# A change to a kernel

A Trainium2 kernel in raw Bass for eight cores. Each change is traced through the code before it is run; then its result is given, and at the end why.

## The inputs

The reference program's inputs, by name, type and shape, before any split over the cores:

~~~text
L0_attn_x: float32 [8, 2048, 2048]
L0_attn_Wi: float32 [128, 2048]
L0_attn_Wo: float32 [2048, 128]
L0_attn_A_log: float32 [128, 16]
L0_attn_Wb: float32 [16, 128]
L0_attn_Wc: float32 [16, 128]
L0_attn_Wdt: float32 [128, 128]
L0_attn_b_dt: float32 [128]
L0_attn_Wg: float32 [128, 2048]
L0_ffn_w_norm: float32 [2048]
L0_ffn_w_gv: float32 [16384, 2048]
L0_ffn_w_out: float32 [2048, 8192]
~~~

## The kernel

This version passes the check below. Parts that the changes do not touch are left out, as marked.

~~~python
import contextlib
import itertools
import numpy as np
import concourse.bass as bass
import concourse.mybir as mybir
from concourse.bass_utils import run_bass_kernel_spmd
F32 = mybir.dt.float32
BF16 = mybir.dt.bfloat16
FP8 = mybir.dt.float8e4
FP16 = mybir.dt.float16
ALU = mybir.AluOpType
AF = mybir.ActivationFunctionType
AX = mybir.AxisListType
S = 2048
D = 2048
NSC = 128
KST = 16
H = 8192
TS = 512
NTS = S // TS
DC = D // 128
HC = H // 128
NT = S // 128
# ... lines 24 to 30 stand in the diff
NU = 2
NQS = 10
NW = 3
NSET = 2 * HC
GATE, VAL = 1, 0
PB, PD, PC, PA = range(4)
CH = (("P1", PA, "A11", "B11", True), ("P7", PD, "S3", "T3", True),
      ("P2", PB, "A12", "B21", True), ("P6", PA, "S2", "T2", False),
      ("P4", PD, "A22", "T4", False), ("P3", PC, "S4", "B22", True),
      ("P5", PA, "S1", "T1", False))
OX = (("P1", PA, "A11", "B11"), ("P7", PD, "S3", "T3"), ("P2", PB, "A12", "B21"),
      ("P4", PD, "A22", "T4"), ("P6", PA, "S2", "T2"), ("P3", PC, "S4", "B22"),
      ("P5", PA, "S1", "T1"))
FOLD = ((PA, 0, 0), (PD, 3, 1), (PB, 0, 2), (PD, 2, 3), (PA, 2, 4), (PC, 1, 5), (PA, 1, 6),
        (PA, 3, 6))
FOLD_PREV = {2: 0, 4: 3, 6: 5, 7: 1}
FOLD_END = (2, 4, 6, 7)
UOP = ("A11", "A21", "S3", "A12", "A22", "S1", "S2", "S4")
URUN = {"A11": 0, "S3": 1, "A12": 2, "A22": 3, "S2": 4, "S4": 5, "S1": 6}
WROW = {"B11": 0, "B22": 1, "B21": 2, "B12": 3, "T1": 4, "T2": 5, "T4": 6, "T3": 7}
NRUN = 32
NPAIR = 16
NUS = 11
AOP = {"A11": 0, "A12": 1, "A22": 2, "S1": 3, "S2": 4, "S3": 5, "S4": 6}
SUM, SSQ, MU, MU2, VAR, SD, RS, V1, V2, SD2, RI, GM, HM, RH, SR, SUMB = range(16)
def n_sign(jp, h, i):
    p = (0, 2, 1, 3)[i] if jp == 0 else i
    return 4 * (2 * jp + (h == VAL)) + p + 1
def n_wsum(jp, h, name):
    return 4 * (2 * jp + (h == VAL)) + {"S3": 1, "S1": 2, "S2": 3, "S4": 4}[name]
def n_prod(n, name):
    order = ("P1", "P2", "P7", "P6", "P4", "P3", "P5") if n == 0 else tuple(c[0] for c in CH)
    return 7 * n + order.index(name) + 1
def n_snap(n, name):
    return 4 * n + ("p1", "p7", "u2", "u4").index(name) + 1
def n_gate(n, v):
    return 2 * (n // 2) + v + 1
def front_loads():
    seq = [("wi",), ("wg",)] + [("xq", 0, c) for c in range(4)] + [("wo",)]
    g = [0]
    def act(n=1):
        for _ in range(n):
            if g[0] < 2 * HC - 2:
                seq.append(("act", g[0]))
                g[0] += 1
    def dve(keep=False):
        if g[0] < 2 * HC - (0 if keep else 2):
            seq.append(("keep" if keep else "dve", g[0]))
            g[0] += 1
    act(2)
    for t in range(NSTEP + 22):
        q, k = divmod(t, KST)
        if t < NSTEP and q + 1 < NTS and k in (1, 3, 5, 7):
            seq.append(("xq", q + 1, (k - 1) // 2))
        act(2 if t < NSTEP and t % 4 == 3 else 1)
        if t >= NSTEP + 8:
            dve()
    for _ in range(NTS):
        dve()
        act()
    while g[0] < 2 * HC - 2:
        act()
        dve()
    dve(True)
    dve(True)
    return seq
ABS_SETS = 44
def out_jobs(n):
    if n == ABS_SETS - 2:
        return 2 * HC - 6 * (ABS_SETS // 2 - 1)
    if n % 2:
        return 1 if n < ABS_SETS - 2 or n in (61, 77, 93, 109, 117) else 0
    if n >= NSET - 2:
        return 0
    return 5 if n < ABS_SETS else 3
WPASS = [int(c) for c in "00101010101010010101010101010111"]
def wpair(M):
    p = WPASS[M]
    return p, WPASS[:M].count(p)
def has_base(i):
# ... lines 111 to 134 left out
    return plan
UNIT_RUNS = [0, 0, 0, 3, 3, 3, 2, 3, 3, 2, 3, 3, 2, 3, 2]
def unit_range(r):
    a = sum(UNIT_RUNS[:r])
    return range(a, a + (UNIT_RUNS[r] if r < len(UNIT_RUNS) else 0))
def opair(G):
    return G if G < 8 else (G - 9) % 8
def n_om(r, x):
    return 7 * r + x + 1
def n_cb(r, k):
    return 8 * r + k + 1
def ulist(m):
    G, l = divmod(m, 8)
    return 2 * opair(G) + (l // 2) % 2, 4 * (G // 8) + 2 * (l // 4) + l % 2
def ustage(m):
    return m if m < 5 else (m - 5) % 3
def uturn(m):
    return 1 if m < 5 else (m - 5) // 3 + 1 + (ustage(m) < 3)
def n_ra(m):
    return m // 2 + 1
def n_rd(m):
    return (m + 1) // 2
def wslot(dp, x):
    return (0, 1, 2, 4, 5, 6, 3)[x] if dp == 0 else 7 + x
def half_loads():
    seq, o = [], 0
    for n in range(NSET):
        jp, s = divmod(n, 4)
        if n == 0:
            seq += [("gv", 0, VAL, i) for i in (0, 2, 1, 3)]
        if s in (1, 3) and jp + 1 < HC // 2:
            seq += [("gv", jp + 1, GATE if s == 1 else VAL, i) for i in range(4)]
        for i in range(out_jobs(n)):
            seq.append(("out", o))
            o += 1
    return seq
G_TILES = [(j, h) for j in range(2, HC) for h in (1, 0)] + [(0, 0), (1, 0), (0, 1), (1, 1)]
def build_program():
    nc = bass.Bass("TRN2", target_bir_lowering=False)
    st = contextlib.ExitStack()
    def din(name, shape):
        return nc.dram_tensor(name, shape, F32, kind="ExternalInput").ap()
    xq = din("xq", [NTS, 4, 128, 4 * TS])
    xn = din("xn", [NT, 128, D])
    wiT = din("wiT", [128, DC * NSC])
    wgT = din("wgT", [128, DC * NSC])
    wdtT = din("wdtT", [NSC, NSC])
    wbT = din("wbT", [NSC, KST])
    wcT = din("wcT", [NSC, KST])
    woT = din("woT", [NSC, D])
    alog = din("alog", [NSC, KST])
    bdt = din("bdt", [NSC, 1])
    wnrep = din("wnrep", [1, D])
    wgvt = din("wgvt", [HC, 2, 128, DC * 128])
    woutT = din("woutT", [HC, 128, D])
    out = nc.dram_tensor("out", [NT, 128, D], F32, kind="ExternalOutput").ap()
    u_sp = nc.dram_tensor("u_sp", [NT, HC // 2, 128, 256], F32, kind="Internal").ap()
    y_sp = nc.dram_tensor("y_sp", [NSC, S], F32, kind="Internal").ap()
    wo_sp = nc.dram_tensor("wo_sp", [NSC, D], BF16, kind="Internal").ap()
    qo_sp = nc.dram_tensor("qo_sp", [2, 8, 2, 128, 16, 256], BF16, kind="Internal").ap()
    r_sp = nc.dram_tensor("r_sp", [8, 2, 128, 4 * TS], F32, kind="Internal").ap()
    def sb(stack, name, shape, dt, side="left"):
        return stack.enter_context(nc.sbuf_tensor(name, shape, dt, side=side))
    def ps(stack, name, shape, dt=F32):
        return stack.enter_context(nc.psum_tensor(name, shape, dt))
    onesf = sb(st, "onesf", [128, 128], F32)
    identf = sb(st, "identf", [128, 128], F32)
    identb = sb(st, "identb", [128, 128], BF16)
    magn = sb(st, "magn", [128, 1], F32)
    magp = sb(st, "magp", [128, 1], F32)
    epsc = sb(st, "epsc", [128, 1], F32)
    nega = sb(st, "nega", [NSC, KST], F32)
    bdt_s = sb(st, "bdt_s", [NSC, 1], F32)
    accg = sb(st, "accg", [128, 2 * HC], F32)
    acco = sb(st, "acco", [128, 2 * HC], F32)
    red2 = sb(st, "red2", [128, 2], F32)
    wsc = sb(st, "wsc", [128, 8], F32)
    st1 = sb(st, "st1", [128, 16 * NT], F32)
    hcl = sb(st, "hcl", [128, NT], F32)
    c1c = sb(st, "c1c", [128, NT], F32)
# ... lines 215 to 223 stand in the diff
    wi_s = sb(sB, "wi_s", [128, DC * NSC], BF16, "right")
    wg_s = sb(sB, "wg_s", [128, DC * NSC], BF16, "right")
    wdt_s = sb(sB, "wdt_s", [NSC, NSC], BF16, "right")
    wdt_f = sb(sB, "wdt_f", [NSC, NSC], F32, "right")
    wbc_f = sb(sB, "wbc_f", [NSC, 2 * KST], F32, "right")
    wbc_b = sb(sB, "wbc_b", [NSC, 2 * KST], BF16, "right")
    alog_s = sb(sB, "alog_s", [NSC, KST], F32, "right")
    carry = sb(sB, "carry", [NSC, KST], F32, "right")
    zbf = sb(sB, "zbf", [NSC, 2 * TS], BF16, "right")
    gsil = sb(sB, "gsil", [NSC, 2 * TS], F32, "right")
    dt_s = sb(sB, "dt_s", [NSC, 2 * TS], F32, "right")
    w_s = sb(sB, "w_s", [NSC, 2 * TS], F32, "right")
    sp2 = sb(sB, "sp2", [NSC, TS], F32, "right")
    ak = sb(sB, "ak", [NSC, 3 * TS], F32, "right")
    uk = sb(sB, "uk", [NSC, 2 * TS], F32, "right")
    stk = sb(sB, "stk", [NSC, 2 * TS], F32, "right")
    pk = sb(sB, "pk", [NSC, 2 * TS], F32, "right")
    yf = sb(sB, "yf", [NSC, TS], F32, "right")
# ... lines 242 to 248 stand in the diff
    c1b = sb(sQ, "c1b", [128, S], F32, "right")
    sA.close()
    Tb = sb(sQ, "Tb", [128, 3 * 8 * TS], FP16, "right")
    sA = contextlib.ExitStack()
    dg = sb(sA, "dg", [128, 2 * TS], F32)
    sA.close()
    sR.close()
    sF = contextlib.ExitStack()
    wop = sb(sF, "wop", [128, NW * 7 * 1024], FP8)
    wa21 = sb(sF, "wa21", [128, 1024], FP8)
    sn = sb(sF, "sn", [128, 4 * TS], F32)
    sg = sb(sF, "sg", [128, 4 * TS], F32)
    Mx = sb(sF, "Mx", [128, S], F32)
    ub = sb(sF, "ub", [128, NU * 2 * TS], F32)
    qs = sb(sF, "qs", [128, NQS * 1024], FP8)
    sF.close()
    s2 = contextlib.ExitStack()
    lt1 = sb(s2, "lt1", [128, 4 * TS], F32)
    wqF = sb(s2, "wqF", [128, 6 * 16 * TS], FP8)
    lt0 = sb(s2, "lt0", [128, 4 * TS], F32)
    s2.close()
    sQ.close()
    pA = contextlib.ExitStack()
    pz = ps(pA, "pz", [NSC, TS])
    pg = ps(pA, "pg", [NSC, TS])
    pb = ps(pA, "pb", [NSC, TS])
    pc = ps(pA, "pc", [NSC, TS])
    py = ps(pA, "py", [NSC, TS])
    pwo = ps(pA, "pwo", [128, 2 * TS])
    ptr = ps(pA, "ptr", [128, D // 2], BF16)
    pA.close()
    pF = contextlib.ExitStack()
    pvg = ps(pF, "pvg", [128, 8 * TS])
    pF.close()
    def sem(name):
        return st.enter_context(nc.semaphore(name))
    s_small, s_wn, s_ysp, s_y0 = sem("small"), sem("wn"), sem("ysp"), sem("y0")
    s_const, s_vconst, s_wdt, s_nega0, s_nega = (sem(n) for n in (
        "const", "vconst", "wdt", "nega0", "nega"))
    rfull = [sem(f"rfull{i}") for i in range(RING)]
    rfree = [sem(f"rfree{i}") for i in range(RING)]
    xfull = [sem(f"xfull{i}") for i in range(NX)]
    s_zg, s_zb, s_gs, s_dtm, s_ln, s_dt, s_w = (sem(n) for n in (
        "zg", "zb", "gs", "dtm", "ln", "dt", "w"))
    s_ak, s_uk, s_st, s_p, s_pb, s_pc, s_yacc, s_cy = (sem(n) for n in (
        "ak", "uk", "st", "p", "pb", "pc", "yacc", "cy"))
    s_yf, s_ybf, s_pwo, s_add, s_sq, s_var, s_v2, s_rt, s_rnd, s_qb, s_ptr, s_q1 = (
        sem(n) for n in ("yf", "ybf", "pwo", "add", "sq", "var", "v2", "rt", "rnd", "qb", "ptr",
                         "q1"))
    s_T, s_dg, s_cm, s_c1, s_red, s_tot, s_mean = (sem(n) for n in (
        "T", "dg", "cm", "c1", "red", "tot", "mean"))
    s_act, s_dve, s_pool = sem("act"), sem("dve"), sem("pool")
    hfull = [sem(f"hfull{i}") for i in range(NHALF)]
    s_ts, s_tsd, s_sign, s_wsum, s_oabs, s_qo, s_so = (sem(n) for n in (
        "ts", "tsd", "sign", "wsum", "oabs", "qo", "so"))
    ufree = [sem(f"us{i}") for i in range(NU)]
    ofree = [sem(f"os{i}") for i in range(NQS)]
    s_tw, s_wnp, s_wnc = sem("tw"), sem("wnp"), sem("wnc")
    s_pr, s_sn, s_x, s_yc, s_g, s_silu, s_u, s_ua, s_mx0, s_mx = (sem(n) for n in (
        "pr", "sn", "x", "yc", "g", "silu", "u", "ua", "mx0", "mx"))
    s_ored, s_otot, s_ord = sem("ored"), sem("otot"), sem("ord")
    wfull = [sem(f"wf{i}") for i in range(14)]
    ust = [sem(f"ust{i}") for i in range(5)]
    ltin = [sem(f"lnt{i}") for i in range(2)]
    rin = [sem(f"rin{i}") for i in range(3)]
    rout = [sem(f"rout{i}") for i in range(2)]
    outd = [sem(f"out{i}") for i in range(3)]
    uin = [sem(f"uin{i}") for i in range(2)]
    uout = [sem(f"uout{i}") for i in range(2)]
    s_y0b, s_wo2, s_om, s_cb, s_yl, s_mu, s_q2d, s_us, s_tu, s_sq2, s_xl, s_last = (sem(n) for n in (
        "y0b", "wo2", "om", "cb", "yl", "mu", "q2d", "us", "tu", "sq2", "xl", "last"))
# ... lines 320 to 326 stand in the diff
    R0 = -(len(FL) - 2) % RING
    def rslot(m):
        return (R0 + m) % RING
    def rturn(m):
        return (m - (rslot(m) - R0) % RING) // RING + 1
    HL = half_loads()
    HM_ = {what: m for m, what in enumerate(HL)}
    def hslot(m):
        return (4 + m) % NHALF
    def hturn(m):
        return (m - (hslot(m) - 4) % NHALF) // NHALF + 1
    def hap(m):
        return ring[:, hslot(m) * 1024:(hslot(m) + 1) * 1024]
    def col(kind, i, n=1):
        return st1[:, kind * NT + i:kind * NT + i + n]
    def half(buf, q):
        return buf[:, (q % 2) * TS:(q % 2 + 1) * TS]
    def akb(t):
        return ak[:, (t % 3) * TS:(t % 3 + 1) * TS]
    def rs(i):
        return res[:, (i % NX) * D:(i % NX + 1) * D]
    def qbi(i):
        return qb[:, (i % 2) * D:(i % 2 + 1) * D]
    xbf = q1[:].bitcast(BF16)
    def xb(q, c):
        return xbf[:, (q * DC + 4 * c) * TS:(q * DC + 4 * c + 4) * TS]
    T_OF = (Ta, Tb)
    def bop(p, name):
        B = lambda kh, q: q1[:, ((2 * p + q) * DC + 8 * kh) * TS:
                             ((2 * p + q) * DC + 8 * kh + 8) * TS]
        if name[0] == "T" and name != "T4":
            i = int(name[1]) - 1
            return T_OF[p][:, i * 8 * TS:(i + 1) * 8 * TS]
        return {"B11": B(0, 0), "B12": B(0, 1), "T4": B(0, 1), "B21": B(1, 0),
                "B22": B(1, 1)}[name]
    def n_T(p, name):
        return 4 * p + {"T3": 1, "T1": 2, "T2": 3, "T4": 4}[name]
    def aop(jp, h, name):
        c = ((2 * jp + (h == VAL)) % NW * 7 + AOP[name]) * 1024
        return wop[:, c:c + 1024]
    def wsrc(jp, h, i):
        return wgvt[2 * jp + i // 2, h][:, (i % 2) * 1024:(i % 2 + 1) * 1024]
    def osrc(i):
        return woutT[i // 2][:, (i % 2) * 1024:(i % 2 + 1) * 1024]
    def tsrc(i):
        (p, c), k = wpair(i // 4), i % 4
        h = k in (1, 3)
        return woutT[32 * p + c + (16 if k in (1, 2) else 0)][:, h * 1024:(h + 1) * 1024]
    def qsl(i):
        return qs[:, (i % NQS) * 1024:(i % NQS + 1) * 1024]
    def n_wfree(jp, h):
        if h == GATE:
            return n_prod(4 * (jp - 2) + 3, "P5") if jp >= 2 else 0
        return n_prod(4 * (jp - 1) + 2, "P5") if jp >= 1 else 0
    def bank(h, b):
        c = ((0 if h == GATE else 4) + b) * TS
        return pvg[:, c:c + TS]
    def bank2(h, b):
        c = ((0 if h == GATE else 4) + b) * TS
        return pvg[:, c:c + 2 * TS]
    def snap_of(i):
        return sn[:, i * TS:(i + 1) * TS]
    def two(buf, v):
        return buf[:, 2 * v * TS:(2 * v + 2) * TS]
    def ubm(m):
        return ub[:, (m % NU) * 2 * TS:(m % NU + 1) * 2 * TS]
    def four(ap):
        return ap.rearrange("p (j t w) -> p j t w", j=2, t=4)
    def quarter(n, v):
        return 2 * ((n // 2) % 2) + v
    s2b = c1b
    yr, wo2 = ring[:, 3072:4096].bitcast(BF16), ring[:, 4096:5120].bitcast(BF16)
    lt2 = ring[:, 3072:5120]
    ta32 = Ta[:, 0:4 * D].bitcast(F32)
    dg2 = ta32[:, D:2 * D]
    wst = Ta[:, 6144:8192].bitcast(FP8)
    q18 = q1[:].bitcast(FP8)
    uslots = [Ta[:, 8192:10240], Ta[:, 10240:12288], Tb[:, 8192:10240], Tb[:, 10240:12288],
              Tb[:, 4096:6144], Tb[:, 6144:8192], Tb[:, 0:2048], Tb[:, 2048:4096],
              Ta[:, 0:2048], Ta[:, 4096:6144], Ta[:, 2048:4096]]
    def uop(G, name):
        return uslots[(8 * G + UOP.index(name)) % NUS]
    def wop2(i):
        o, i = (q18, i) if i < 8 else (wqF, i - 8)
        return o[:, i * 8192:(i + 1) * 8192]
    def stc(m):
        k = ustage(m)
        return ring[:, k * 1024:(k + 1) * 1024] if k < 3 else q1[
            :, 12288 + (k - 3) * 2048:12288 + (k - 2) * 2048].bitcast(F32)
    def lts(r):
        return ((lt0[:], lt1[:])[r % 2] if r < 16 else (lt0[:], lt1[:], lt2)[(r - 16) % 3])
    def ltb(r, b):
        return lts(r)[:, b * TS:(b + 1) * TS]
    def obank(r, b):
        return bank(GATE if r % 2 == 0 else VAL, b)
    def rbank(k, b):
        return bank(GATE, ((PB, PD), (PB, PC))[k][b])
    def unit_bank(t):
        return wst[:, (t % 2) * 2048:(t % 2 + 1) * 2048]
    def n_us(G, name):
        return 4 * G + {"S3": 1, "S1": 2, "S2": 3, "S4": 4}[name]
    def round_wait(e, m):
        e.wait_ge(s_q2, n_ra(m))
        if m >= 1:
            e.wait_ge(s_q2d, n_rd(m))
    def slot_wait(e, G, k):
        idx = 8 * G + k
        if idx >= NUS:
            g, name = (idx - NUS) // 8, UOP[(idx - NUS) % 8]
            if name == "A21":
                e.wait_ge(s_us, 4 * g + 2)
            else:
                e.wait_ge(s_om, n_om(2 * g + 1, URUN[name]))
        elif idx < 2:
            e.wait_ge(s_pr, n_prod(NSET - 3, "P5"))
        elif idx < 8:
            e.wait_ge(s_pr, n_prod(NSET - 1, ("P7", "P6", "P5")[idx // 2 - 1]))
        elif idx == 9:
            e.wait_ge(s_rows, 4)
        else:
            e.wait_ge(s_yr, 1 if idx == 8 else 2)
    def wn_bank(c):
        return (pwo[:, 0:TS], pwo[:, TS:2 * TS], pb[:], pc[:])[c]
    def tile_step(t):
        now = divmod(t - 16, 8) if 16 <= t < 16 + NT * 4 else (None, None)
        old = divmod(t - 24, 8) if t >= 24 and (t - 24) % 8 < 6 and (t - 24) // 8 < NT // 2 else (
            None, None)
        return now, old
    LASTS = NSTEP + 22
    def sp_program(e):
        src = {"wi": lambda w: wiT, "wg": lambda w: wgT, "wo": lambda w: woT,
               "xq": lambda w: xq[w[1], w[2]]}
        for m, what in enumerate(FL):
            if rturn(m) > 1:
                e.wait_ge(rfree[rslot(m)], rturn(m) - 1)
            e.dma_start(out=rap[rslot(m)], in_=src[what[0]](what) if what[0] in src
                        else wgvt[G_TILES[what[1]]]).then_inc(rfull[rslot(m)], 16)
        for m, what in enumerate(HL):
            if 1 <= m <= 4:
                e.wait_ge(s_sign, n_sign(0, GATE, hslot(m)))
            elif m > 4:
                half_free(e, HL[m - NHALF])
            half_load(e, m, what)
        for m in range(len(HL) - NHALF, len(HL)):
            half_free(e, HL[m])
        for i in range(NU):
            e.wait_ge(ufree[i], 16 * sum(m % NU == i for m in range(HC)))
        for m in range(3):
            load_u(e, m)
        e.dma_start(out=wo2, in_=wo_sp).then_inc(s_wo2, 16)
        for i in range(118, 128):
            e.wait_ge(ofree[i % NQS], 16 * n_all(i))
        load_x(e, 0)
        e.wait_ge(s_pr, n_prod(NSET - 3, "P5"))
        load_w(e, 0, 0, 0)
        e.dma_start(out=ta32[:, 0:1024], in_=y_sp[:, 0:1024]).then_inc(s_y0, 16)
        load_w(e, 0, 0, 1)
        for m in (3, 4):
            load_u(e, m)
        load_w(e, 0, 0, 2)
        e.dma_start(out=ta32[:, 1024:2048], in_=y_sp[:, 1024:2048]).then_inc(s_y0b, 16)
        e.wait_ge(s_pr, n_prod(NSET - 1, "P1"))
        load_w(e, 0, 0, 3)
        e.wait_ge(s_pr, n_prod(NSET - 1, "P2"))
        load_w(e, 0, 0, 4)
        for m in range(5, 8):
            load_u(e, m)
        e.wait_ge(s_pr, n_prod(NSET - 1, "P4"))
        load_w(e, 0, 0, 5)
        round_wait(e, 4)
        load_w(e, 0, 0, 6)
        e.wait_ge(s_pr, n_prod(NSET - 1, "P3"))
        load_w(e, 0, 1, 0)
        e.wait_ge(s_pr, n_prod(NSET - 1, "P5"))
        load_x(e, 1)
        load_w(e, 0, 1, 1)
        e.wait_ge(s_x, NSET)
        e.wait_ge(s_yc, NSET)
        load_w(e, 0, 1, 2)
        load_u(e, 8)
        e.wait_ge(s_mx, NSET)
        load_w(e, 0, 1, 3)
        load_u(e, 9)
        e.wait_ge(s_tr2, 2)
        load_w(e, 0, 1, 4)
        e.wait_ge(s_ua, NSET)
        for i in range(NU):
            e.wait_ge(ufree[i], 16 * sum(m % NU == i for m in range(NSET)))
        load_w(e, 0, 1, 5)
        load_w(e, 0, 1, 6)
        load_u(e, 10)
        for m in (11, 12):
            load_u(e, m)
        load_x(e, 2)
        for m in range(13, 19):
            load_u(e, m)
        load_u(e, 19)
        load_x(e, 3)
        for m in range(20, 23):
            load_u(e, m)
        for r in range(3, 14):
            load_u(e, 4 * r + 11)
            load_u(e, 4 * r + 12)
            load_x(e, r + 1)
            load_u(e, 4 * r + 13)
            load_u(e, 4 * r + 14)
        load_u(e, 67)
        w_again(e, 14, 0)
        load_u(e, 68)
        w_again(e, 14, 1)
        load_x(e, 15)
        w_again(e, 14, 2)
        load_u(e, 69)
        w_again(e, 14, 3)
        load_u(e, 70)
        w_again(e, 14, 4)
        w_again(e, 14, 5)
        load_u(e, 71)
        w_again(e, 14, 6)
        load_u(e, 72)
        w_again(e, 15, 0)
        load_u(e, 73)
        w_again(e, 15, 1)
        load_u(e, 74)
# ... lines 551 to 620 left out
    def pe_program(e):
        def zg_mm(q, c):
            m = FM[("xq", q, c)]
            e.wait_ge(rfree[rslot(m)], rturn(m))
            if c == 0:
                if q == 0:
                    e.wait_ge(rfree[rslot(1)], rturn(1))
# ... lines 628 to 646 left out
        def wo_mm(i, h):
# ... lines 648 to 650 left out
            if i == 0 and h == 0:
                m = FM[("wo",)]
                e.wait_ge(rfree[rslot(m)], rturn(m))
# ... lines 654 to 660 left out
        def trans(i, h):
# ... lines 662 to 665 left out
            for k in range(8):
                r = e.transpose(ptr[:, k * 128:(k + 1) * 128],
                                qbi(i)[:, (8 * h + k) * 128:(8 * h + k + 1) * 128], identb[:])
            r.then_inc(s_ptr, 1)
# ... lines 670 to 683 left out
        for t in range(LASTS):
# ... lines 685 to 701 left out
            (g, s), (go, so) = tile_step(t)
# ... lines 703 to 712 left out
            if go is not None:
                a, b = 2 * go, 2 * go + 1
                if 1 <= so < 5:
                    trans(*((a, 0), (a, 1), (b, 0), (b, 1))[so - 1])
# ... lines 717 to 858 left out
    def dve_program(e):
# ... lines 860 to 868 left out
        def cast(what, o):
            m = FM[what]
            e.wait_ge(rfull[rslot(m)], 16 * rturn(m))
            e.tensor_copy(out=o, in_=rap[rslot(m)]).then_inc(rfree[rslot(m)], 1)
        def abs_tile(kind):
# ... lines 874 to 878 left out
            e.wait_ge(rfull[rslot(m)], 16 * rturn(m))
            r = e.tensor_reduce(out=accg[:, i:i + 1], in_=rap[rslot(m)], axis=AX.X, op=ALU.add,
                                apply_absolute_value=True)
            if kind == "dve":
                r.then_inc(rfree[rslot(m)], 1)
            else:
                keep_n.append(mark(r))
        g_order = [(m, w[1]) for m, w in enumerate(FL) if w[0] in ("dve", "keep")]
# ... lines 887 to 943 left out
        def add_res(i, h):
            r = rs(i)[:, h * 1024:(h + 1) * 1024]
# ... lines 946 to 950 left out
        def mean(i0):
# ... lines 952 to 954 left out
            done(e.tensor_scalar_mul(out=c(MU), in0=c(SUM), scalar1=1.0 / D))
            done(e.tensor_mul(out=c(MU2), in0=c(MU), in1=c(MU)))
        def stats(i0):
            c = lambda k: col(k, i0, 2)
            e.wait_ge(s_sq, i0 + 2)
            e.scalar_tensor_tensor(out=c(VAR), in0=c(SSQ), scalar=1.0 / D, in1=c(MU2),
# ... lines 961 to 968 left out
        def g_of(i):
            if i == 0:
                e.wait_ge(s_wnc, 4)
            e.wait_ge(s_sq, i + 1)
            done(e.scalar_tensor_tensor(out=rs(i), in0=rs(i), scalar=col(MU, i), in1=wnb[:],
                                        op0=ALU.subtract, op1=ALU.mult))
            g_marks[i] = mark(e.tensor_reduce(out=col(GM, i), in_=rs(i), axis=AX.X, op=ALU.max,
# ... lines 976 to 987 left out
        def round_up(i):
            e.tensor_scalar(out=rs(i), in0=rs(i), scalar1=col(SR, i), scalar2=MAGIC, op0=ALU.mult,
# ... lines 990 to 1007 left out
        for t in range(LASTS):
# ... lines 1009 to 1013 left out
            (g, s), (go, so) = tile_step(t)
# ... lines 1015 to 1035 left out
            if go is not None and so == 0:
                round_up(2 * go + 1)
# ... lines 1038 to 1066 left out
        last_act = max(m for m, w in enumerate(FL) if w[0] == "act")
        e.wait_ge(rfree[rslot(last_act)], rturn(last_act))
# ... lines 1069 to 1071 left out
        done(e.tensor_scalar(out=wsc[:, 0:1], in0=pwo[:, 0:1], scalar1=1.0 / (2 * H * D),
# ... lines 1073 to 1136 left out
        def mean_out():
            e.wait_ge(s_otot, 1)
            e.tensor_scalar(out=wsc[:, 3:4], in0=bank(GATE, PC)[:, 0:1], scalar1=1.0 / (H * D),
# ... lines 1140 to 1259 left out
        def ln_stats(G):
# ... lines 1261 to 1266 left out
            done(e.tensor_scalar_mul(out=c(MU), in0=c(SUM), scalar1=1.0 / D))
# ... lines 1268 to 1272 left out
            e.scalar_tensor_tensor(out=c(VAR), in0=c(SSQ), scalar=1.0 / D, in1=c(MU2),
# ... lines 1274 to 1284 left out
        for i in (0, 2):
            a = ring[:, i * 1024:(i + 1) * 1024]
# ... lines 1287 to 1414 left out
            fold(r, 0)
            if ahead:
                mul(m + 2)
            if r >= 18 and r % 2 == 0:
                ln_stats(G - 1)
            fold(r, 1)
            for t in itertools.islice(todo, 1):
                unit(t)
            if r >= 18 and r % 2 == 0:
                ln_out(G - 1)
            fold(r, 2)
            if ahead:
                mul(m + 3)
                round_here(m + 3)
            fold(r, 3)
            for t in itertools.islice(todo, 1):
                unit(t)
            if ahead and r % 2:
                usum(G + 1, "S1")
                usum(G + 1, "S2")
            elif ahead:
                usum(G + 1, "S3")
            fold(r, 4)
            if ahead and r % 2:
                usum(G + 1, "S4")
            fold(r, 5)
            for t in todo:
                unit(t)
            fold(r, 6)
            if r >= 16:
                fold(r, 7)
        ln_stats(NPAIR - 1)
        ln_out(NPAIR - 1)
    def act_program(e):
        n_chain = [0]
        def done(r):
            n_chain[0] += 1
            r.then_inc(s_act, 1)
            e.wait_ge(s_act, n_chain[0])
        g_order = [(m, w[1]) for m, w in enumerate(FL) if w[0] == "act"]
        g_next = [0]
        def abs_tile(n=1):
            for _ in range(n):
                if g_next[0] >= len(g_order):
                    return
                m, i = g_order[g_next[0]]
                g_next[0] += 1
                e.wait_ge(rfull[rslot(m)], 16 * rturn(m))
                e.activation(out=rap[rslot(m)], in_=rap[rslot(m)], func=AF.Abs,
                             accum_out=accg[:, i:i + 1]).then_inc(rfree[rslot(m)], 1)
        def xload(i):
            if i < NT:
                e.dma_start(out=rs(i), in_=xn[i]).then_inc(xfull[i % NX], 16)
        def zg_out(q):
            e.wait_ge(s_zg, q + 1)
            if q >= 2:
                e.wait_ge(s_pc, 16 * (q - 1))
            e.copy(out=half(zbf, q), in_=pz[:]).then_inc(s_zb, 1)
            if q >= 2:
                e.wait_ge(s_yf, q - 1)
            e.activation(out=half(gsil, q), in_=pg[:], func=AF.Silu).then_inc(s_gs, 1)
        def softplus(q):
            d = half(dt_s, q)
            e.wait_ge(s_dtm, q + 1)
            if q == 0:
                e.wait_ge(s_small, 80)
            if q >= 2:
                e.wait_ge(s_ak, 16 * (q - 1))
            e.activation(out=d, in_=pg[:], func=AF.Relu, bias=bdt_s[:])
            if q >= 1:
                e.wait_ge(s_dt, q)
            done(e.activation(out=sp2[:], in_=pg[:], func=AF.Abs, bias=bdt_s[:]))
            r = e.activation(out=sp2[:], in_=sp2[:], func=AF.Exp, scale=-1.0)
            if q == 0:
                n_chain[0] += 1
                r.then_inc(s_act, 1)
                e.activation(out=nega[:], in_=alog_s[:], func=AF.Exp).then_inc(s_nega0, 1)
                e.wait_ge(s_act, n_chain[0])
            else:
                done(r)
# ... lines 1495 to 1503 stand in the diff
            e.wait_ge(s_v2 if k else s_var, i0 // 2 + 1)
            if i0 == 0 and k == 0:
                e.wait_ge(s_vconst, 4)
            e.activation(out=c(SD2 if k else SD), in_=c(V2 if k else VAR), func=AF.Sqrt,
                         bias=epsc[:]).then_inc(s_rt, 1)
        def round_down(i):
            e.wait_ge(s_rnd, i + 1)
            if i >= 2:
                e.wait_ge(s_ptr, 2 * (i - 2) + 2)
            e.activation(out=qbi(i), in_=rs(i), func=AF.Identity, bias=magn[:]).then_inc(s_qb, 1)
        def trans_out(i, h):
            ts, c0 = i // 4, (i % 4) * 128
            o = q1[:, (ts * DC + 8 * h) * TS:(ts * DC + 8 * h + 8) * TS].rearrange(
                "p (k w) -> p k w", k=8)[:, :, c0:c0 + 128]
            e.wait_ge(s_ptr, 2 * i + h + 1)
            e.copy(out=o, in_=ptr.ap().rearrange("p (k w) -> p k w", k=8)).then_inc(s_q1, 1)
        for i in range(NX):
            xload(i)
        e.wait_ge(s_wnp, 4)
        for c in range(4):
            e.copy(out=wnb[:, c * TS:(c + 1) * TS], in_=wn_bank(c)).then_inc(s_wnc, 1)
        zg_out(0)
        softplus(0)
        abs_tile(2)
        for t in range(LASTS):
            q, k = divmod(t, KST)
            if t < NSTEP and q + 1 < NTS:
                if k == 10:
                    zg_out(q + 1)
                elif k == 11:
                    softplus(q + 1)
            abs_tile(2 if t < NSTEP and t % 4 == 3 else 1)
            (g, s), (go, so) = tile_step(t)
            if g is not None:
                if s == 6:
                    root(2 * g, 0)
                elif s == 7:
                    root(2 * g, 1)
                elif s == 2:
                    square(2 * g)
                elif s == 4:
                    square(2 * g + 1)
            if go is not None:
                a, b = 2 * go, 2 * go + 1
                if so < 2:
                    round_down(a + so)
                    e.wait_ge(s_qb, a + so + 1)
                    xload(a + so + NX)
                else:
                    trans_out(*((a, 0), (a, 1), (b, 0), (b, 1))[so - 2])
        for b in range(NTS):
            abs_tile(1)
            if b == 0:
                e.wait_ge(s_yacc, NSTEP)
                e.wait_ge(s_ysp, 16 * (NTS + 1))
            e.wait_ge(s_cm, b + 1)
            e.copy(out=c1b[:, b * TS:(b + 1) * TS], in_=(pb, pc)[b % 2][:]).then_inc(s_c1, 1)
        while g_next[0] < len(g_order):
            abs_tile(1)
        e.wait_ge(s_mean, 1)
        def sign(jp, h, i, a):
            o = aop(jp, h, ("A11", "A12", None, "A22")[i]) if i != 2 else wa21[:]
            if i == 2 and (jp, h) != (0, GATE):
                e.wait_ge(s_wsum, n_wsum(jp, h, "S1") - 4)
            if i == 0 and n_wfree(jp, h):
                e.wait_ge(s_pr, n_wfree(jp, h))
            e.activation(out=o, in_=a, func=AF.Sign, bias=magn[:], saturate=False).then_inc(
                s_sign, 1)
        n_scaled = [2]
        def tern(jp, h, i):
            n_scaled[0] += 1
            e.wait_ge(s_ts, n_scaled[0])
            sign(jp, h, i, hap(HM_[("gv", jp, h, i)]))
        def abs_out(i):
            m = HM_[("out", i)]
            e.wait_ge(hfull[hslot(m)], 16 * hturn(m))
            e.activation(out=hap(m), in_=hap(m), func=AF.Abs,
                         accum_out=acco[:, i:i + 1]).then_inc(s_oabs, 1)
        def store_base(i):
            (p, c), k = wpair(i // 4), i % 4
            e.wait_ge(s_qo, i + 1)
            e.dma_start(out=qo_sp[p, k, :, :, c, :].rearrange("d p w -> p d w"),
                        in_=qsl(i).bitcast(BF16).rearrange("p (d w) -> p d w", d=2)).then_inc(
                            ofree[i % NQS], 16)
        def store_sums(M):
            z = wpair(M)[1]
            for n, k in enumerate((0, 3, 1, 2)):
                i = 4 * M + k
                e.wait_ge(s_tw, 4 * z + n + 1)
                e.dma_start(out=qo_sp[0, 4 + k, :, :, z, :].rearrange("d p w -> p d w"),
                            in_=qsl(i).bitcast(BF16).rearrange("p (d w) -> p d w", d=2)).then_inc(
                                ofree[i % NQS], 16)
        def tern_out(i):
            m = HM_[("out", 2 * HC + i)]
            e.wait_ge(hfull[hslot(m)], 16 * hturn(m))
            if i == 0:
                e.wait_ge(s_so, 1)
            r = e.activation(out=hap(m), in_=hap(m), func=AF.Identity, scale=wsc[:, 4:5],
                             bias=magp[:])
            n_chain[0] += 1
            r.then_inc(s_act, 1)
            if i >= 1 and has_base(i - 1):
                store_base(i - 1)
            if i >= 9 and (i - 9) % 4 == 0 and WPASS[(i - 9) // 4] == 0:
                store_sums((i - 9) // 4)
            e.wait_ge(s_act, n_chain[0])
            if i >= NQS:
                e.wait_ge(ofree[i % NQS], 16 * n_before(i))
            e.activation(out=qsl(i), in_=hap(m), func=AF.Sign, bias=magn[:],
                         saturate=False).then_inc(s_qo, 1)
        SN = {"p1": (0, "P1", PA), "u2": (1, "P6", PA), "u4": (2, "P5", PA), "p7": (3, "P7", PD)}
        def snap(n, name):
            i, prod, b = SN[name]
            e.wait_ge(s_pr, n_prod(n, prod))
            if n >= 1:
                e.wait_ge(s_x if i < 2 else s_yc, n)
            e.copy(out=snap_of(i), in_=bank(1 - n % 2, b)).then_inc(s_sn, 1)
        def through(n, v):
            h, m, q = 1 - n % 2, 2 * (n // 2) + v, quarter(n, v)
            if h == GATE:
                e.wait_ge(s_g, n_gate(n, v))
                e.activation(out=two(sg, v), in_=two(sg, v), func=AF.Silu).then_inc(s_silu, 1)
            else:
                e.wait_ge(s_u, m + 1)
                e.dma_start(out=u_sp[4 * q:4 * q + 4, n // 4].rearrange("t p w -> p t w"),
# ... lines 1629 to 1647 left out
        for x, i in enumerate((0, 2, 1, 3)):
# ... lines 1649 to 1652 left out
            sign(0, GATE, i, ring[:, i * 1024:(i + 1) * 1024])
# ... lines 1654 to 1697 left out
        def squares(r, k):
# ... lines 1699 to 1707 left out
            e.activation(out=wst[:, 0:1024].bitcast(BF16), in_=ltb(r, blk), func=AF.Square,
# ... lines 1709 to 1751 left out
    def pool_program(e):
# ... lines 1753 to 1763 left out
        e.wait_ge(rfree[rslot(m)], rturn(m))
# ... lines 1765 to 1777 left out
        for t in range(LASTS):
            q, k = divmod(t, KST)
            if t < NSTEP and q + 1 < NTS and k in (1, 3, 5, 7):
                c = (k - 1) // 2
                m = FM[("xq", q + 1, c)]
                e.wait_ge(rfull[rslot(m)], 16 * rturn(m))
                e.tensor_copy(out=xb(q + 1, c), in_=rap[rslot(m)]).then_inc(rfree[rslot(m)], 1)
# ... lines 1785 to 1797 left out
        for i in (1, 3):
            scale(ring[:, i * 1024:(i + 1) * 1024])
# ... lines 1800 to 1845 left out
    st.close()
    return nc
def kernel(L0_attn_x, L0_attn_Wi, L0_attn_Wo, L0_attn_A_log, L0_attn_Wb,
# ... lines 1849 to 1856 left out
    shared = {
# ... lines 1858 to 1860 left out
        "wnrep": f(a(L0_ffn_w_norm).reshape(1, D)),
        "wgvt": f(W4.transpose(1, 0, 4, 3, 2).reshape(HC, 2, 128, DC * 128)),
        "woutT": f(a(L0_ffn_w_out).T.reshape(HC, 128, D)),
# ... lines 1864 to 1866 left out
    for b in range(B):
# ... lines 1868 to 1870 left out
        m["xn"] = f(x[b]).reshape(NT, 128, D)
        in_maps.append(m)
    res = run_bass_kernel_spmd(nc, in_maps, core_ids=list(range(B)))
    out = np.empty((B, S, D), np.float32)
    for b in range(B):
        out[b] = np.asarray(res.results[b]["out"]).reshape(S, D)
    return out
~~~

## The check

Each version is built for the chip and then run in the instruction-level simulator with its race detector on. The run must end, and the outputs must be finite and agree with the reference within bounds. A version can fail by a data race, a semaphore race, a deadlock, NaN or inf, wrong values, a read of memory that it has not written, or a refusal by the build. The simulator fills memory that was never written with NaN and refuses most reads of bytes that still belong to an earlier tile. The race detector takes semaphore waits and drains, with what follows from them, as order. Queue order serves between TensorE's matmuls and transposes, except in the row-tile case below; on another engine it does not order a compute instruction's write after an earlier compute instruction's read, whatever the distance. It also counts as data races, when nothing orders them, two engines on one PSUM bank and 32-partition quadrant, reads included; two matmuls from different row tiles of one tiling mode into one bank and quadrant; and two Pool instructions in which different Q7 cores both read or both write the same 16 partitions, the cores being counted from each operand's start partition. A wait on an engine's compute instruction covers its earlier compute instructions. Most reads of SBUF or PSUM bytes last written under another tensor's name are refused, padding included.

## Change 1, to the kernel above

~~~diff
--- before.py
+++ after.py
@@ -24,7 +24,7 @@
 EPS = 1e-5
 QB = 127.0
 MAGIC = 12582912.0
-RING = 4
+RING = 5
 NX = 4
 NSTEP = NTS * KST
 NHALF = 5
@@ -215,9 +215,12 @@
     c2c = sb(st, "c2c", [128, NT], F32)
     sQ = contextlib.ExitStack()
     q1 = sb(sQ, "q1", [128, NTS * DC * TS], FP16)
+    sW = contextlib.ExitStack()
+    ringw = sb(sW, "ringw", [128, RING * 2048], F32)
+    sW.close()
     ring = sb(sQ, "ring", [128, NHALF * 1024], F32)
     sR = contextlib.ExitStack()
-    ringb = sb(sR, "ringb", [128, 2 * 2048], F32)
+    ringb = sb(sR, "ringb", [128, RING * 2048 - NHALF * 1024], F32)
     sA = contextlib.ExitStack()
     sB = contextlib.ExitStack()
     wo_s = sb(sA, "wo_s", [NSC, D], BF16)
@@ -242,7 +245,6 @@
     ybf = sb(sA, "ybf", [NSC, 2 * TS], BF16)
     res = sb(sA, "res", [128, NX * D], F32)
     qb = sb(sA, "qb", [128, 2 * D], BF16)
-    sqj = sb(sA, "sqj", [128, D], BF16)
     wnb = sb(sA, "wnb", [128, D], F32)
     sB.close()
     Ta = sb(sQ, "Ta", [128, 3 * 8 * TS], FP16, "right")
@@ -320,7 +322,7 @@
     s_tr2, s_red2, s_dgs, s_rows, s_s2b, s_yr = (sem(n) for n in (
         "tr2", "red2", "dgs", "rows", "s2b", "yr"))
     s_q2, s_var2, s_sd2, s_fin = (sem(n) for n in ("q2", "var2", "sd2", "fin"))
-    rap = [ring[:, 0:2048], ring[:, 2048:4096], ringb[:, 0:2048], ringb[:, 2048:4096]]
+    rap = [ringw[:, i * 2048:(i + 1) * 2048] for i in range(RING)]
     FL = front_loads()
     FM = {what[:2] if what[0] in ("act", "dve", "keep") else what: m
           for m, what in enumerate(FL)}
@@ -1495,9 +1497,9 @@
             e.activation(out=sp2[:], in_=sp2[:], func=AF.Ln, bias=1.0).then_inc(s_ln, 1)
         def square(i):
             e.wait_ge(s_add, 2 * i + 2)
-            if i >= 1:
-                e.wait_ge(s_sq, i)
-            e.activation(out=sqj[:], in_=rs(i), func=AF.Square,
+            if i >= 2:
+                e.wait_ge(s_ptr, 2 * (i - 2) + 2)
+            e.activation(out=qbi(i), in_=rs(i), func=AF.Square,
                          accum_out=col(SSQ, i)).then_inc(s_sq, 1)
         def root(i0, k):
             c = lambda kind: col(kind, i0, 2)
~~~

### Trace

**Step 1. The hunks in order.**
- `RING = 5`: alters `R0`, `rslot`, `rturn`, and the `rfull` and `rfree` lists.
- `ringw` is a new [128, 10240] F32 tensor. It is opened and closed before `ring`, so `ring` and `ringb` lie over its bytes. `ringb` grows from 4096 to 5120 columns.
- `sqj` (D BF16 columns, 4 KiB) is removed.
- `rap` becomes five slices of `ringw`.
- `square(i)`: the junk output moves from `sqj` to `qbi(i)`. The wait `s_sq >= i` goes, and `s_ptr >= 2 * (i - 2) + 2` comes for i >= 2.

**Step 2. Space.** `ringb` grows by 1024 F32 columns, 4096 bytes. `sqj` returned 2048 × 2 = 4096 bytes. While `sA` is open the sum is unchanged. After `sA.close()`, `ringb` still carries the extra 4 KiB beside `Tb`, but the `sA` buffers, 32 KiB of `res` among them, are gone. `ringw` needs 40 KiB, the same as `ring` plus `ringb`. Space closes.

**Step 3. Slots and turns.** `front_loads` gives 7 entries at the head and 12 later `xq` entries. Acts: 2, then 86 trips with 16 doubled, which is 104. `dve` for t = 72..85 gives 14. The NTS loop adds 4 + 4, which reaches 126. Two keeps follow. So `len(FL)` = 7 + 12 + 128 = 147 and `R0 = -145 % 5 = 0`. Slot is m % 5 and turn is m // 5 + 1: m = 0 has turn 1, m = 73 has slot 3 and turn 15, m = 146 has slot 1 and turn 30. SP waits `rfree >= turn - 1`. The keeps m = 145 and 146 fall in slots 0 and 1. The arithmetic is consistent, and an extra slot only lets SP run further ahead.

**Step 4. Is `qbi(i)` a legal output for the square?** It is [128, 2048] BF16 in SBUF, the shape and dtype of `sqj`, written by ScalarE. Legal.

**Step 5. Does the new write to `qbi(i)` have order against its readers?** `qbi(i)` shares a half with `qbi(i - 2)`. The readers of that half are PE's transposes in `trans(i - 2, 0)` and `trans(i - 2, 1)`, each of which ends with `r.then_inc(s_ptr, 1)`. After both, `s_ptr` is 2 * (i - 2) + 2. The wait names exactly that count, so the write after read is ordered. The later `round_down(i)` writes the same half behind `s_rnd`. `stats` waits on `s_sq` on the way there, so that pair is ordered too. As a data order the wait is right.

**Step 6. Can the new wait be met where it stands in ACT's program?** Take the first trip with i >= 2. `tile_step(26)` gives now = divmod(10, 8) = (1, 2) and old = divmod(2, 8) = (0, 2). In ACT's loop at t = 26 the `g` branch runs first: `elif s == 2: square(2 * g)`, which is `square(2)`. It waits for `s_ptr >= 2`. Only after it does the `go` branch run `trans_out(*((a, 0), ...)[so - 2])`, which is `trans_out(0, 0)`. At t = 24 and 25 ACT ran `round_down(0)` and `round_down(1)`, so no `trans_out` has been issued yet.

On PE, `trans(a, 0)` comes at so = 1 and `trans(a, 1)` at so = 2. `s_ptr` reaches 1 with `trans(0, 0)` and 2 only with `trans(0, 1)`.

Both halves transpose into `ptr[:, k * 128:(k + 1) * 128]` for k = 0..7, the same 1024 BF16 columns whatever h is. `ptr` is 2 KiB, one bank; the seven other banks are `pz`, `pg`, `pb`, `pc`, `py` and two for `pwo`. So `trans(0, 1)` overwrites everything `trans_out(0, 0)` reads.

**Step 7. Does `trans(0, 1)` wait for `trans_out(0, 0)`?** The opening lines of `trans` are left out. The printed lines still settle the need: one bank, written whole by each call and read whole by ACT's `e.copy(out=o, in_=ptr.ap()...)`, whose only signal is `then_inc(s_q1, 1)`. The Trainium skill's PSUM page says that two engines on one bank and quadrant at once collide, and that such accesses must be guarded by semaphore. The starting version passes a detector that counts this, so PE must take order from that copy, or from something later on ACT, before `trans(0, 1)`.

The circle is then:
- ACT stands at `square(2)` until `s_ptr >= 2`.
- `s_ptr` gets its second increment from `trans(0, 1)`.
- `trans(0, 1)` waits for the release of `ptr` by `trans_out(0, 0)`.
- `trans_out(0, 0)` is behind `square(2)` in ACT's in-order program.

Nothing else increments `s_ptr`. ScalarE is strict FIFO by the skill, so `trans_out(0, 0)` cannot overtake. The removed wait `s_sq >= 1` depended only on ACT's own `square(0)` and closed no such circle.

**Step 8. The odd square and later trips.** `square(3)` at s = 4, t = 28, would need `s_ptr >= 4`, which is `trans(1, 1)`. ACT's `trans_out(1, 0)` stands in the same step after it, so it has the same shape. The middle trip g = 4, t = 50 repeats it: `square(8)` needs 14, while `trans_out(6, 0)` follows. None is reached, because t = 26 already stops.

**Step 9. The half loads over the new slot 2.** `hslot(0)` = 4, so half load 0 writes `ring[:, 4096:5120]`. These bytes are now the first half of `rap[2]`. SP issues it with no printed wait for m = 0; the body of `half_load` is left out. The last front load in slot 2 is m = 142, an act tile. SP's last wait before then is `rfree[1] >= 29`, the DVE tile m = 141, and before it the act tile m = 140. Neither orders ACT's read and in-place write of m = 142. On the printed lines this is a data race, but it comes at the end of the front.

**Step 10. The kept tiles.** m = 145 and 146 are loaded under the name `ringw`. `scale(ring[:, i * 1024:...])` and `sign(0, GATE, i, ring[:, ...])` then take the same bytes under the name `ring`. Before, `rap[0]` and `rap[1]` were slices of `ring`. That is a refused read, later still, behind `s_mean`.

**Step 11. Weighing.** Three faults stand. The circle at t = 26 holds on every schedule and comes first. It stops ACT, then PE and DVE, and SP starves on `rfree`, so the unordered half load and the refused read are never reached. The forecast is a deadlock between `square(2)` and `trans_out(0, 0)` through `ptr`. The part not printed is PE's wait on `s_q1`, which the single bank makes necessary.

Verdict before the run: it deadlocks (chance of passing: 2 in 100).

### Result

The version deadlocked.

~~~text
DeadlockException: Deadlock detected!
simulate(): machine quiescent with 5 timeline(s) still parked — deadlock:
  Core 0: PE waits for ACT, ACT waits for PE.
  Core 0: PE is stuck at I-349 (EventSemaphore, just before kernel.py:669): q1 (Sem149) is 0 and must be >= 1. ACT I-19597 (TensorCopy, kernel.py:1521) would add 1, but comes 3 instructions after I-19594, where ACT is stuck; 31 more instructions would add to it.
  Core 0: ACT is stuck at I-19594 (EventSemaphore, just before kernel.py:1502): ptr (Sem148) is 1 and must be >= 2. PE I-357 (Matmult, kernel.py:669) would add 1, but comes 8 instructions after I-349, where PE is stuck; 30 more instructions would add to it.
  Core 0: DVE is stuck at I-13794 (EventSemaphore, just before kernel.py:915): pb (Sem134) is 29 and must be >= 30. PE I-359 (Matmult, kernel.py:647) would add 1, but comes 10 instructions after I-349, where PE is stuck; 34 more instructions would add to it.
  Core 0: SP is stuck at I-25619 (EventSemaphore, just before kernel.py:464): rfree0 (Sem114) is 10 and must be >= 11. PL I-24725 (TensorCopy, kernel.py:1786) would add 1, but comes 22 instructions after I-24703, where PL is stuck; 18 more instructions would add to it.
  Core 0: PL is stuck at I-24703 (EventSemaphore, just before kernel.py:1776): dt (Sem128) is 2 and must be >= 3. DVE I-13817 (TensorTensor, kernel.py:907) would add 1, but comes 23 instructions after I-13794, where DVE is stuck; 1 more instruction would add to it.
~~~

## Trying a fix

Steps 6 and 7 found it: ACT I-19594 is `square(2)` at line 1502, wanting ptr 2; PE I-349 in `trans(0, 1)` wants q1 1 from I-19597, `trans_out(0, 0)`, behind it. The patch squares after `trans_out` and mends steps 9 and 10 too.

~~~diff
--- before.py
+++ after.py
@@ -323,5 +323,5 @@
         "tr2", "red2", "dgs", "rows", "s2b", "yr"))
     s_q2, s_var2, s_sd2, s_fin = (sem(n) for n in ("q2", "var2", "sd2", "fin"))
-    rap = [ringw[:, i * 2048:(i + 1) * 2048] for i in range(RING)]
+    rap = [(ring if i < 2 else ringw)[:, i * 2048:(i + 1) * 2048] for i in range(RING)]
     FL = front_loads()
     FM = {what[:2] if what[0] in ("act", "dve", "keep") else what: m
@@ -465,5 +465,8 @@
                         else wgvt[G_TILES[what[1]]]).then_inc(rfull[rslot(m)], 16)
         for m, what in enumerate(HL):
-            if 1 <= m <= 4:
+            if m == 0:
+                last = len(FL) - RING
+                e.wait_ge(rfree[rslot(last)], rturn(last))
+            elif 1 <= m <= 4:
                 e.wait_ge(s_sign, n_sign(0, GATE, hslot(m)))
             elif m > 4:
@@ -1542,8 +1545,4 @@
                 elif s == 7:
                     root(2 * g, 1)
-                elif s == 2:
-                    square(2 * g)
-                elif s == 4:
-                    square(2 * g + 1)
             if go is not None:
                 a, b = 2 * go, 2 * go + 1
@@ -1554,4 +1553,6 @@
                 else:
                     trans_out(*((a, 0), (a, 1), (b, 0), (b, 1))[so - 2])
+            if g is not None and s in (2, 4):
+                square(2 * g + s // 4)
         for b in range(NTS):
             abs_tile(1)
~~~

`trans_out(a, 0)` or `trans_out(b, 0)` now frees `ptr` before the square waits for the second transpose. Half load 0 waits for `m = 142`, slot 2, turn 29, which depends on no half load. Slots 0 and 1 keep the name `ring` and slots 2 to 4 `ringw`, on separate bytes. Space is unchanged. The risk is a left-out DVE wait on `s_sq` that closes another circle, or a left-out order over the shifted `sA` buffers; both look unlikely. Chance of passing: 82 in 100.

The patched version passed the check.

The patched version passed, not run on a chip, so the circle is gone with `RING = 5` and the freed `sqj` kept. The patch cures it: both squares stay in their trips, behind the `trans_out` that frees `ptr`. It gives up `square(2)` running before `trans_out(0, 0)`, and half load 0 before tile 142 is consumed. The hunks for steps 9 and 10 were tested only together with the first, so neither is proven needed.

## Why change 1 failed

The deciding rule comes from the code and the message: a wait must not stand, in its own queue, before the instruction that the producer of its count needs. The Trainium skill's PSUM page adds that ScalarE's queue is strict FIFO.

In the starting kernel `square` wrote `sqj` and, besides the `s_add` wait that every version has, waited only on ACT's own `s_sq`, so it could stand before `trans_out`.

A chip would hang too: ACT takes its instructions in order and PE keeps its matmuls in program order, so the same two waits face each other (not run).

The trace in hindsight. The forecast of a deadlock was right. Steps 6 and 7 decided it. Step 7 rested on the left-out opening lines of `trans`; the first result settles that doubt, since PE does wait there for q1 >= 1.

Step 7 has one false detail, "The removed wait `s_sq >= 1`". For `square(2)` the removed wait was `s_sq >= 2`, met by `square(1)`. It was still ACT's own count, so the conclusion holds.

These counts recompute: 147 loads, `R0` = 0, m = 142 an act tile in slot 2, and 14 for `square(8)`.

The faults of steps 9 and 10 were never reached by a run, and step 9 also rested on the left-out `half_load`.

To carry over. When a wait on another engine's count is added or moved, as here when scratch output moved into a shared buffer, check whether that count needs, directly or through further engines, an instruction standing later in the waiter's own in-order queue.
